# A change to a kernel

A Trainium2 kernel in raw Bass. Each change is traced through the code before it is run; then its result is given, and at the end why.

## The inputs

From the reference program:

~~~python
kernel_name = 'mk_gnn_resnorm_d2_gnn_r16_554ca6'
~~~

The reference program's inputs, by name, type and shape:

~~~text
x: float32 [6250, 256]
src: int32 [100000]
dst: int32 [100000]
edge_type_3: int32 [100000]
node_type_4: int32 [6250]
L0_gnn_W: float32 [256, 256]
L1_gnn_W_Q: float32 [3, 4, 8, 32, 32]
L1_gnn_W_K: float32 [3, 4, 8, 32, 32]
L1_gnn_W_V: float32 [3, 4, 8, 32, 32]
L1_gnn_W_E: float32 [3, 3, 8, 32, 32]
L1_gnn_mu: float32 [3, 8, 3]
L1_gnn_Wo: float32 [3, 256, 256]
L1_gnn_bo: float32 [3, 256]
L1_gnn_ln1_g: float32 [3, 256]
L1_gnn_ln1_b: float32 [3, 256]
L1_gnn_ln2_g: float32 [3, 256]
L1_gnn_ln2_b: float32 [3, 256]
L1_gnn_w1: float32 [3, 256, 1024]
L1_gnn_b1: float32 [3, 1024]
L1_gnn_w2: float32 [3, 1024, 256]
L1_gnn_b2: float32 [3, 256]
L1_gnn_out_g: float32 [256]
L1_gnn_out_b: float32 [256]
~~~

## The kernel

This version passes the check below. Parts that the changes do not touch are left out, as marked.

~~~python
import concourse.bass as bass
from concourse import mybir
from contextlib import ExitStack
F32 = mybir.dt.float32
I32 = mybir.dt.int32
BF16 = mybir.dt.bfloat16
ALU = mybir.AluOpType
ACT = mybir.ActivationFunctionType
AX = mybir.AxisListType
PE_ENGINE = mybir.EngineType.PE
DVE_ENGINE = mybir.EngineType.DVE
P = 128
N, E, D = 6250, 100000, 256
LAYERS, HEADS, HD = 3, 8, 32
NODE_TYPES, EDGE_TYPES = 4, 3
HIDDEN = 4 * D
WINDOWS = 50
# ... lines 18 to 22 left out
BLOCK = 8
# ... lines 24 to 33 left out
EPS = 1e-5
# ... lines 35 to 37 left out
UROW = D + HEADS
# ... lines 39 to 44 left out
def need(eng, sem, value):
    if isinstance(value, int) and value <= 0:
        return
    eng.wait_ge(sem, value)
def need_apart(eng, sem, value):
    if isinstance(value, int) and value <= 0:
        return
    eng.wait_ge(sem, value)
    eng.nop(nofuse=True)
# ... lines 54 to 58 left out
    _, words = nc.values_load_multi_w_load_instructions(
        row[0:1, bass.ds(start, count)], [engine],
        skip_runtime_bounds_check_because="windows are clamped to 0..WINDOWS-1 where they are computed")
    return words
RSQRT_SIGNALS = 11
SEED = 0x5F3759DF
def reciprocal_sqrt(v, value, root, bits, half, done, count):
    at = [count]
# ... lines 67 to 72 left out
    for _ in range(3):
# ... lines 74 to 88 left out
        turned = ctx.enter_context(nc.semaphore("const_turned"))
# ... lines 90 to 92 left out
            def _(sp):
                sp.wait_ge(cleared, 1)
                sp.dma_start(type_rows[0:whole, :],
                             g.node_type[0:whole * P].rearrange("(w p) -> w p", p=P)).then_inc(loaded, 16)
                sp.dma_start(type_rows[whole:whole + 1, 0:N - whole * P],
                             g.node_type[whole * P:N].rearrange("(w p) -> w p", w=1)).then_inc(loaded, 16)
            @block.tensor
            def _(t):
                t.wait_ge(made, 6)
                t.wait_ge(masks, 3)
                t.transpose(g.ps[:, 0, 0:WINDOWS], type_rows_f[:], g.ident[0:WINDOWS, 0:WINDOWS]).then_inc(turned, 1)
# ... lines 104 to 139 left out
        def sb(name, shape, dt=F32):
            return ctx.enter_context(nc.sbuf_tensor(name, shape, dt))
        def sem(name):
            s = ctx.enter_context(nc.semaphore(name))
            sems.append(s)
            return s
# ... lines 146 to 166 left out
        loaded, pad_set, vec, turned, columned, hot_ready, hot_used = (
            sem("ix_loaded"), sem("ix_pad"), sem("ix_vec"), sem("ix_turned"), sem("ix_columned"),
            sem("ix_hot"), sem("ix_hot_used"))
        parted, counted, deg_ready, diag_ready, spread, pick_ready, picked, evac, stored, idx_ready = (
            sem("ix_parted"), sem("ix_counted"), sem("ix_deg"), sem("ix_diag"), sem("ix_spread"),
            sem("ix_pick"), sem("ix_picked"), sem("ix_evac"), sem("ix_stored"), sem("ix_idx"))
        ps = g.ps
# ... lines 174 to 367 left out
def block_records(nc, g):
    QUAD = 4
    TURNS = BLOCKS // QUAD
    with ExitStack() as ctx:
        def sb(name, shape, dt=F32):
            return ctx.enter_context(nc.sbuf_tensor(name, shape, dt))
        def sem(name):
            s = ctx.enter_context(nc.semaphore(name))
            sems.append(s)
            return s
# ... lines 378 to 384 left out
        keyed, turned, copied, ends_ready, crossed, vec, rec_ready, stored, rec_free = (
            sem("br_keyed"), sem("br_turned"), sem("br_copied"), sem("br_ends"), sem("br_crossed"),
            sem("br_vec"), sem("br_rec"), sem("br_stored"), sem("br_free"))
        with nc.Block() as block:
            @block.sync
            def _(sp):
                sp.sem_inc(rec_free, 1)
                with sp.Fori(0, TURNS) as i:
                    sp.wait_ge(rec_ready, i + 1)
                    sp.dma_start(g.rec_d[bass.ds(QUAD * i, QUAD)].rearrange("b p r -> p b r"), rec[:]).then_inc(stored, 16)
                    sp.wait_ge(stored, 16 * i + 16)
                    sp.sem_inc(rec_free, 1)
# ... lines 397 to 408 left out
            def _(act):
                with act.Fori(0, TURNS) as i:
                    act.wait_ge(turned, i + 1)
                    act.copy(kt[:], g.ps[:, 0, :].rearrange("p (q e) -> p q e", q=QUAD)).then_inc(copied, 1)
# ... lines 413 to 461 left out
def gcn_edges(nc, g):
    with ExitStack() as ctx:
        def sb(name, shape, dt=F32):
            return ctx.enter_context(nc.sbuf_tensor(name, shape, dt))
        def sem(name):
            s = ctx.enter_context(nc.semaphore(name))
            sems.append(s)
            return s
        sems = []
        rows = sb("gc_rows", [P, 2 * RING, D])
# ... lines 472 to 478 left out
        dist_ready, hot_ready, summed, added = sem("gc_dist_ready"), sem("gc_hot_ready"), sem("gc_summed"), sem("gc_added")
# ... lines 480 to 558 left out
def scale_nodes(nc, g):
    with ExitStack() as ctx:
        x = ctx.enter_context(nc.sbuf_tensor("sn_x", [P, 2, D], F32))
        xs = ctx.enter_context(nc.sbuf_tensor("sn_xs", [P, 2, D], F32))
        loaded = [ctx.enter_context(nc.semaphore(f"sn_loaded{b}")) for b in range(2)]
        stored = [ctx.enter_context(nc.semaphore(f"sn_stored{b}")) for b in range(2)]
        scaled = ctx.enter_context(nc.semaphore("sn_scaled"))
        TURNS = WINDOWS // 2
        with nc.Block() as block:
            @block.sync
            def _(sp):
                def load(i):
                    for b in range(2):
                        need(sp, scaled, 2 * i + b - 1)
                        sp.dma_start(x[:, b, :], g.x_d[bass.ds(P * (2 * i + b), P), :]).then_inc(loaded[b], 16)
                load(0)
                with sp.Fori(1, TURNS) as i:
                    load(i)
            @block.vector
            def _(v):
                def scale(i):
                    for b in range(2):
                        factor = g.dis[:, bass.ds(2 * i + b, 1)]
                        v.wait_ge(loaded[b], 16 * i + 16)
                        need(v, stored[b], 16 * i)
                        v.tensor_scalar(xs[:, b, :], x[:, b, :], factor, None,
                                        ALU.mult).then_inc(scaled, 1)
                scale(0)
                with v.Fori(1, TURNS) as i:
                    scale(i)
            @block.scalar
            def _(act):
                def store(i):
                    for b in range(2):
                        act.wait_ge(scaled, 2 * i + b + 1)
                        act.dma_start(g.xs_d[bass.ds(P * (2 * i + b), P), :], xs[:, b, :]).then_inc(stored[b], 16)
                store(0)
                with act.Fori(1, TURNS) as i:
                    store(i)
# ... lines 598 to 603 stand in the diff
            return ctx.enter_context(nc.sbuf_tensor(name, shape, dt))
        def sem(name):
            s = ctx.enter_context(nc.semaphore(name))
            sems.append(s)
# ... lines 608 to 716 stand in the diff
        def sb(name, shape, dt=F32):
            return ctx.enter_context(nc.sbuf_tensor(name, shape, dt))
        def sem(name):
            s = ctx.enter_context(nc.semaphore(name))
            sems.append(s)
            return s
        sems = []
        wk = sb("pj_wk", [P, HEADS, HD])
        wkt = sb("pj_wkt", [HD, HEADS, P])
# ... lines 726 to 733 left out
        w_in, kt_turned, kt_copied, w_mixed, mu_scaled, w_ready = (
            sem("pj_w_in"), sem("pj_kt_turned"), sem("pj_kt_copied"), sem("pj_w_mixed"), sem("pj_mu_scaled"),
            sem("pj_w_ready"))
        x_in = [sem(f"pj_x_in{b}") for b in range(2)]
        stored = [sem(f"pj_stored{b}") for b in range(2)]
        masked, turned, copied, mixed, out_v, out_k, out_q = (
            sem("pj_masked"), sem("pj_turned"), sem("pj_copied"), sem("pj_mixed"), sem("pj_out_v"), sem("pj_out_k"),
            sem("pj_out_q"))
        TURNS = WINDOWS // 2
        ps = g.ps
# ... lines 744 to 758 left out
                def store(i):
                    for b in range(2):
                        n = 2 * i + b
                        sp.wait_ge(out_k, n + 1)
                        rows = g.tab_d[:, bass.ds(P * n, P), :].rearrange("t p c -> p t c")
                        sp.dma_start(rows[:, :, 0:D], ks[:, b].rearrange("p t h e -> p t (h e)")).then_inc(stored[b], 16)
                        sp.dma_start(rows[:, :, D:ROW],
                                     vs[:, b].rearrange("p h e -> p (h e)")[:, None, :]
                                     .to_broadcast([P, EDGE_TYPES, D])).then_inc(stored[b], 16)
# ... lines 768 to 783 left out
                def turn(n, b):
                    t.wait_ge(masked, n + 1)
                    need(t, copied, n)
                    for h in range(HEADS):
                        tr = t.transpose(ps[:, h // 4, (h % 4) * P:(h % 4 + 1) * P],
                                         xm[:, b, h].rearrange("p t d -> p (t d)"), g.ident[:])
                    tr.then_inc(turned, 1)
                def mix(n, b):
                    t.wait_ge(copied, n + 1)
                    need(t, out_v, 3 * (n - 1))
                    need(t, out_k, n - 1)
                    for k, heads in enumerate(BANK_HEADS):
                        for h in heads:
                            mm = t.matmul(bank(b, k)[:, h - heads[0]], xmt[:, b, h, :], w[:, h], start=True, stop=True)
                    mm.then_inc(mixed, 1)
# ... lines 799 to 810 left out
                def load(i, b):
                    need(act, masked, 2 * i + b - 1)
                    act.dma_start(x[:, b, :], g.x_d[bass.ds(P * (2 * i + b), P), :]).then_inc(x_in[b], 16)
# ... lines 814 to 817 left out
                def copy(n, b):
                    act.wait_ge(turned, n + 1)
                    need(act, mixed, n - 1)
                    act.copy(xmt[:, b].rearrange("p (k h) n -> p k (h n)", k=2), ps[:, 0:2, :]).then_inc(copied, 1)
# ... lines 822 to 832 left out
                def turn(i, more=True):
                    copy(2 * i, 0)
                    if more:
                        load(i + 1, 0)
                    out(i - 1, 1)
                    copy(2 * i + 1, 1)
                    if more:
                        load(i + 1, 1)
                    out(i, 0)
# ... lines 842 to 894 left out
SOFT_TURN, SOFT_CROSS, SOFT_OUT, SOFT_RESCALE = 2, 3, 4, 7
def attention_edges(nc, g, layer):
    with ExitStack() as ctx:
        def sb(name, shape, dt=F32):
            return ctx.enter_context(nc.sbuf_tensor(name, shape, dt))
        def sem(name):
            s = ctx.enter_context(nc.semaphore(name))
            sems.append(s)
            return s
# ... lines 904 to 922 left out
        fade = sb("at_fade", [P, 2, HEADS])
# ... lines 924 to 926 left out
        before = PASS_LANDED * (layer + 1)
        (dist_ready, hot_ready, turned, copied, q_ready, multiplied, scored, weighed, summed, added) = (
            sem("at_dist_ready"), sem("at_hot_ready"), sem("at_turned"), sem("at_copied"), sem("at_q_ready"),
            sem("at_multiplied"), sem("at_scored"), sem("at_weighed"), sem("at_summed"), sem("at_added"))
        (scores_turned, soft, ends_ready, crossed, less_ready, less_turned, faded, weights_ready, rescaled) = (
            sem("at_scores_turned"), sem("at_soft"), sem("at_ends_ready"), sem("at_crossed"),
            sem("at_less_ready"), sem("at_less_turned"), sem("at_faded"),
            sem("at_weights_ready"), sem("at_rescaled"))
        ps = g.ps
        TURN_BANK, Q_BANK, SUM_BANK, SOFT_BANK = 0, 2, 4, 6
# ... lines 937 to 945 left out
        def soft_block(i, k, stage):
            if k % BLOCK != stage:
                return None
            b = 2 * i + k // BLOCK - 1
            if isinstance(b, int) and not 0 <= b < BLOCKS:
                return None
            return b, (k // BLOCK - 1) % 2
        with nc.Block() as block:
# ... lines 954 to 1011 left out
                def turn(i):
                    steps(i, lambda k, at: emit(k, at, i))
# ... lines 1014 to 1061 left out
                def turn(i):
                    windows = []
                    steps(i, lambda k, at: emit(k, at, i, windows))
# ... lines 1065 to 1069 left out
            def _(v):
                def emit(k, at, i, windows):
# ... lines 1072 to 1088 left out
                    if weigh_now:
# ... lines 1090 to 1093 left out
                        values = kv[:, 2 * slot:2 * slot + 2, D:ROW].rearrange("p j (h e) -> p j h e", h=HEADS)
# ... lines 1095 to 1097 left out
                    if maxima:
                        b, par = maxima
                        v.wait_ge(scores_turned, b + 1)
                        v.wait_ge(rec_in[par], 8 * (b - par) + 16)
                        need(v, crossed, b)
                        v.tensor_tensor(ends[:, CROSS - 1:CROSS], g.tile_hot[:, TILES - 1:TILES],
                                        ends_max[:, 1 - par, 1:2], ALU.mult)
                        v.tensor_scalar(floor[:], ps[:, SOFT_BANK + par, SCORES_T], FLOOR, None, ALU.max).then_inc(soft, 1)
                    if across:
# ... lines 1107 to 1112 stand in the diff
                        v.wait_ge(multiplied, n + 1)
                        if u == 0:
                            need(v, scores_turned, 2 * turn + par - 1)
                        v.tensor_reduce(score[:, par, 2 * u:2 * u + 2, :],
                                        kv[:, 2 * slot:2 * slot + 2, 0:D].rearrange("p j (h e) -> p j h e", h=HEADS),
                                        AX.X, ALU.add).then_inc(scored, 1)
                    if k == 0:
                        windows.extend(load_words(nc, g.window_rows[0:1, g.shifts.index(LAG_ADD)], DVE_ENGINE, RING * i, RING))
                    if maxima:
                        b, par = maxima
                        v.wait_ge(soft, 8 * b + 2)
                        v.tensor_tensor_scan(run[:], rec[:, par, REC_PEN:REC_PEN + P], floor[:], 0.0, ALU.add,
                                             ALU.max).then_inc(soft, 1)
                    if across:
                        b, par = across
                        v.wait_ge(soft, 8 * b + 6)
                        v.tensor_tensor(fall[:], ps[:, SOFT_BANK + par, P + CROSS - 1:P + CROSS], ends_max[:, par, 0:1],
                                        ALU.subtract).then_inc(soft, 1)
# ... lines 1131 to 1144 stand in the diff
                        keep = g.keep[:, bass.ds(n, 1)]
                        v.wait_ge(summed, n + 1)
                        need(v, added, n)
                        if slot % BLOCK == 0:
                            v.wait_ge(rescaled, 2 * turn + slot // BLOCK + 1)
                        v.scalar_tensor_tensor(out=rows, in0=rows, scalar=keep,
                                               in1=ps[:, SUM_BANK + slot % 2, 0:UROW], op0=ALU.mult, op1=ALU.add).then_inc(added, 1)
                    if maxima:
                        b, par = maxima
# ... lines 1154 to 1161 left out
                    if across:
                        b, par = across
# ... lines 1164 to 1171 left out
                        v.tensor_tensor(less[:], ps[:, SOFT_BANK + par, SCORES_T], top_all[:], ALU.subtract).then_inc(less_ready, 1)
                def turn(i):
                    windows = []
                    steps(i, lambda k, at: emit(k, at, i, windows))
                v.memset(ends_max[:], 0.0).then_inc(soft, 1)
                v.wait_ge(soft, 1)
                turn(0)
                with v.Fori(1, ROUNDS) as i:
# ... lines 1180 to 1212 stand in the diff
            return ctx.enter_context(nc.sbuf_tensor(name, shape, dt))
        def sem(name):
            s = ctx.enter_context(nc.semaphore(name))
            sems.append(s)
            return s
# ... lines 1218 to 1224 left out
        rows = sb("an_rows", [P, 6, D])
# ... lines 1226 to 1229 left out
        at = sb("an_at", [P, 2, 2, P])
        xb = sb("an_xb", [P, 2, 2, D])
        y = sb("an_y", [P, 2, D])
        yn = sb("an_yn", [P, 2, D])
        yg = sb("an_yg", [P, 2, D])
        zn = sb("an_zn", [P, 2, D])
        zg = sb("an_zg", [P, 2, D])
        scratch = NormTiles(sb, "an")
        x1 = sb("an_x1", [P, 2, 2, D])
        x1b = sb("an_x1b", [P, 2, 2, D])
# ... lines 1240 to 1242 left out
        w_in = sem("an_w_in")
        x_in = [sem(f"an_x_in{b}") for b in range(2)]
        stored = [sem(f"an_stored{b}") for b in range(2)]
        (b1_turned, b1_copied, shared, averaged, a_turned, a_copied, attended, vec1, x1_ready, x1_turned, x1_copied,
         hidden, activated, fed, vec2, normed, x_biased, x1_biased, gained) = (
            sem("an_b1_turned"), sem("an_b1_copied"), sem("an_shared"), sem("an_averaged"), sem("an_a_turned"),
# ... lines 1249 to 1271 stand in the diff
                sp.dma_start(wo[:], g.wo[bass.ds(layer, 1)].rearrange("a (c k) n -> k (a c) n", c=2)).then_inc(w_in, 16)
                for k, dram in enumerate((g.bo, g.ln1_g, g.ln1_b, g.b2, g.ln2_g, g.ln2_b)):
                    sp.dma_start(rows[:, k, :], dram[bass.ds(layer, 1), :].to_broadcast([P, D])).then_inc(w_in, 16)
                sp.dma_start(b1_row[:], g.b1[bass.ds(layer, 1)].rearrange("a (c k) -> (a c) k", c=HC)).then_inc(w_in, 16)
                sp.dma_start(w1[:], g.w1[bass.ds(layer, 1)].rearrange("a (c k) n -> k (a c) n", c=2)).then_inc(w_in, 16)
                sp.dma_start(w2[:], g.w2[bass.ds(layer, 1)].rearrange("a (c k) n -> k (a c) n", c=HC)).then_inc(w_in, 16)
                def emit(n, b, i):
                    if real(n):
                        need(sp, x_biased, n - 1)
                        sp.dma_start(x[:, b], g.x_d[bass.ds(2 * P * n, 2 * P), :].rearrange("(a p) c -> p a c", a=2)).then_inc(x_in[b], 16)
                    if real(n - 2):
# ... lines 1283 to 1289 stand in the diff
            def _(t):
                t.wait_ge(w_in, 16 * 10)
                t.transpose(ps[:, 2, 0:HC], b1_row[:], g.ident[0:HC, 0:HC]).then_inc(b1_turned, 1)
                t.wait_ge(b1_copied, 1)
                def emit(n, b, i):
                    if real(n):
                        t.wait_ge(averaged, n + 1)
                        need(t, a_copied, n)
                        for q in range(4):
                            tr = t.transpose(ps[:, 0, q * P:(q + 1) * P], a[:, b, q // 2, (q % 2) * P:(q % 2 + 1) * P], g.ident[:])
                        tr.then_inc(a_turned, 1)
                    if real(n - 2):
                        t.wait_ge(activated, HC * (n - 1))
                        need(t, vec2, CHAIN2 * (n - 3) + 1)
                        for w in range(2):
                            for c in range(HC):
                                mm = t.matmul(ps[:, 7, w * D:(w + 1) * D], ht[:, c, w * P:(w + 1) * P], w2[:, c, :],
                                              start=c == 0, stop=c == HC - 1)
                        mm.then_inc(fed, 1)
                    if real(n - 1):
                        t.wait_ge(x1_ready, n)
                        need(t, x1_copied, n - 1)
                        for c in range(2):
                            for w in range(2):
                                q = 2 * c + w
                                tr = t.transpose(ps[:, 2, q * P:(q + 1) * P], x1[:, 1 - b, w, c * P:(c + 1) * P], g.ident[:])
                        tr.then_inc(x1_turned, 1)
                    if real(n):
                        t.wait_ge(a_copied, n + 1)
                        need(t, vec1, CHAIN1 * (n - 1) + 1)
                        for w in range(2):
                            for c in range(2):
                                mm = t.matmul(ps[:, 1, w * D:(w + 1) * D], at[:, w, c, :], wo[:, c, :], start=c == 0, stop=c == 1)
                        mm.then_inc(attended, 1)
                    if real(n - 1):
                        t.wait_ge(x1_copied, n)
                        for f in range(HC):
                            if f % 2 == 0:
                                need(t, activated, HC * (n - 2) + f + 2)
                            for c in range(2):
                                mm = t.matmul(ps[:, 3 + f // 2, (f % 2) * 2 * P:(f % 2 + 1) * 2 * P],
# ... lines 1331 to 1337 stand in the diff
                act.copy(b1[:], ps[:, 2, 0:HC]).then_inc(b1_copied, 1)
                act.wait_ge(b1_copied, 1)
                def emit(n, b, i):
                    if real(n):
                        act.wait_ge(a_turned, n + 1)
                        need(act, attended, n)
                        act.copy(at[:].rearrange("p w c n -> p (w c n)"), ps[:, 0, :]).then_inc(a_copied, 1)
                    if real(n - 1):
                        act.wait_ge(x1_turned, n)
                        need(act, hidden, HC * (n - 1))
                        act.copy(x1t[:].rearrange("p c w n -> p (c w n)"), ps[:, 2, :]).then_inc(x1_copied, 1)
                        need(act, fed, n - 1)
                        for f in range(HC):
# ... lines 1351 to 1357 stand in the diff
                def emit(n, b, i):
                    if real(n):
                        pool.wait_ge(x_in[b], 16 * i + 16)
                        need(pool, vec1, CHAIN1 * (n - 2) + 1)
                        nc.gpsimd.tensor_tensor(xb[:, b], x[:, b], both(rows[:, BO]), ALU.add).then_inc(x_biased, 1)
                    if real(n - 2):
                        need(pool, normed, n - 2)
                        pool.wait_ge(vec2, CHAIN2 * (n - 1))
                        nc.gpsimd.tensor_tensor(zg[:], zn[:], both(rows[:, LN2_G]), ALU.mult).then_inc(gained, 1)
                        pool.wait_ge(gained, n - 1)
                        need(pool, stored[b], 16 * (i - 1))
                        nc.gpsimd.tensor_tensor(out[:, b], zg[:], both(rows[:, LN2_B]), ALU.add).then_inc(normed, 1)
# ... lines 1370 to 1376 stand in the diff
                def average(n, b):
                    sums = g.sums[:, bass.ds(2 * UROW * n, 2 * UROW)].rearrange("p (w c) -> p w c", w=2)
                    need(v, a_turned, n - 1)
                    v.tensor_scalar(some[:, b], sums[:, :, D:UROW], SOFT_EPS, None, ALU.add).then_inc(shared, 1)
# ... lines 1381 to 1383 left out
                    v.tensor_tensor(a[:, b].rearrange("p w (h e) -> p w h e", h=HEADS),
                                    sums[:, :, 0:D].rearrange("p w (h e) -> p w h e", h=HEADS),
                                    part[:, b, :, :, None].to_broadcast([P, 2, HEADS, HD]), ALU.mult).then_inc(averaged, 1)
                average(0, 0)
                def emit(n, b, i):
                    if real(n + 1):
                        average(n + 1, 1 - b)
                    if real(n - 2):
                        v.wait_ge(fed, n - 1)
                        v.wait_ge(x1_biased, n - 1)
                        count = CHAIN2 * (n - 2)
                        v.tensor_tensor(y[:], ps[:, 7, :].rearrange("p (w c) -> p w c", w=2), x1b[:, b], ALU.add).then_inc(vec2, 1)
                        v.wait_ge(vec2, count + 1)
                        need(v, gained, n - 2)
                        layer_norm(v, y, scratch, zn, vec2, count + 1)
                    if real(n):
                        v.wait_ge(attended, n + 1)
                        v.wait_ge(x_biased, n + 1)
                        count = CHAIN1 * n
                        v.tensor_tensor(y[:], ps[:, 1, :].rearrange("p (w c) -> p w c", w=2), xb[:, b], ALU.add).then_inc(vec1, 1)
                        v.wait_ge(vec1, count + 1)
                        layer_norm(v, y, scratch, yn, vec1, count + 1)
# ... lines 1406 to 1412 stand in the diff
        def sb(name, shape, dt=F32):
            return ctx.enter_context(nc.sbuf_tensor(name, shape, dt))
        def sem(name):
            s = ctx.enter_context(nc.semaphore(name))
# ... lines 1417 to 1486 stand in the diff
          "L1_gnn_ln2_b", "L1_gnn_w1", "L1_gnn_b1", "L1_gnn_w2", "L1_gnn_b2", "L1_gnn_out_g", "L1_gnn_out_b"]
def gnn_kernel(nc, ins, out):
    g = Shared()
# ... lines 1490 to 1492 left out
    def dram(name, shape, dt=F32):
        return nc.dram_tensor(name, shape, dt, kind="Internal").ap()
    g.x_d = dram("x_state", (NPAD, D))
    g.x1_d = dram("x_first", (NPAD, D))
# ... lines 1497 to 1500 left out
    with ExitStack() as ctx:
        def sb(name, shape, dt=F32):
            return ctx.enter_context(nc.sbuf_tensor(name, shape, dt))
        g.ps = ctx.enter_context(nc.psum_tensor("ps", [P, 8, 512], F32))
        g.ident = sb("ident", [P, P])
        g.iota = sb("iota", [P, P])
        g.ones = sb("ones", [P, P])
        g.zeros = sb("zeros", [P, D])
# ... lines 1509 to 1512 left out
        g.dis = sb("dis", [P, WINDOWS])
# ... lines 1514 to 1516 left out
        g.sums = sb("sums", [P, (WINDOWS + 1) * UROW])
        g.landed = [ctx.enter_context(nc.semaphore(f"landed{k}")) for k in range(RING)]
        constants(nc, g)
        with nc.sbuf_tensor("before", [P, BLOCKS], F32) as g.before, \
# ... lines 1521 to 1548 left out
~~~

## The check

Each version is built for the chip and then run in the instruction-level simulator with its race detector on. The run must end, and the outputs must be finite and agree with the reference within bounds. A version can fail by a data race, a semaphore race, a deadlock, NaN or inf, wrong values, a read of memory that it has not written, or a refusal by the build. The simulator fills memory that was never written with NaN and refuses most reads of bytes that still belong to an earlier tile.

## Change 1, to the kernel above

~~~diff
--- before.py
+++ after.py
@@ -598,6 +598,49 @@
                 for b in range(2):
                     act.wait_ge(stored[b], 16 * TURNS)
         end_phase(nc, loaded + stored + [scaled])
+class NormTiles:
+    def __init__(self, sb, name):
+        self.stat = sb(name + "_stat", [P, 2, 6])
+        self.mom = sb(name + "_mom", [P, 2, 2])
+        self.var = sb(name + "_var", [P, 2])
+        self.rstd = sb(name + "_rstd", [P, 2])
+        self.bits = sb(name + "_bits", [P, 2], I32)
+        self.half = sb(name + "_half", [P, 2])
+NORM_SIGNALS = 4 + RSQRT_SIGNALS
+def layer_norm(v, y, s, out, done, count):
+    for a in range(2):
+        d = v.bn_stats(s.stat[:, a, :], y[:, a, :])
+    d.then_inc(done, 1)
+    need_apart(v, done, count + 1)
+    for a in range(2):
+        d = v.bn_aggr(s.mom[:, a, :], s.stat[:, a, :])
+    d.then_inc(done, 1)
+    v.wait_ge(done, count + 2)
+    v.tensor_scalar(s.var[:], s.mom[:, :, 1], EPS, None, ALU.add).then_inc(done, 1)
+    v.wait_ge(done, count + 3)
+    reciprocal_sqrt(v, s.var[:], s.rstd[:], s.bits[:], s.half[:], done, count + 3)
+    for a in range(2):
+        d = v.tensor_scalar(out[:, a, :], y[:, a, :], s.mom[:, a, 0:1], s.rstd[:, a:a + 1], ALU.subtract, ALU.mult)
+    d.then_inc(done, 1)
+    v.wait_ge(done, count + NORM_SIGNALS)
+def both(vector):
+    return vector[:, None, :].to_broadcast([P, 2, D])
+STEPS = WINDOWS // 2
+assert STEPS % 2 == 1
+def real(m):
+    return not isinstance(m, int) or 0 <= m < STEPS
+def node_steps(eng, emit):
+    def turn(i):
+        for b in range(2):
+            emit(2 * i + b, b, i)
+    turn(0)
+    turn(1)
+    with eng.Fori(2, STEPS // 2) as i:
+        turn(i)
+    turn(STEPS // 2)
+    turn(STEPS // 2 + 1)
+def two_windows(dram, n):
+    return dram[bass.ds(2 * P * n, 2 * P), :].rearrange("(a p) c -> p a c", a=2)
 def gcn_nodes(nc, g):
     with ExitStack() as ctx:
         def sb(name, shape, dt=F32):
@@ -608,109 +651,80 @@
             return s
         sems = []
         w = sb("gn_w", [P, 2, D])
-        x = sb("gn_x", [P, 2, D])
-        a = sb("gn_a", [P, 2, D])
+        x = sb("gn_x", [P, 2, 2, D])
+        a = sb("gn_a", [P, 2, 2, D])
         at = sb("gn_at", [P, 2, 2, P])
         y = sb("gn_y", [P, 2, D])
-        stat = sb("gn_stat", [P, 2, 6])
-        mom = sb("gn_mom", [P, 2, 2])
-        rstd = sb("gn_rstd", [P, 2, 1])
-        var = sb("gn_var", [P, 1])
-        bits = sb("gn_bits", [P, 1], I32)
-        half = sb("gn_half", [P, 1])
-        out = sb("gn_out", [P, 2, D])
+        scratch = NormTiles(sb, "gn")
+        out = sb("gn_out", [P, 2, 2, D])
         w_in = sem("gn_w_in")
         x_in = [sem(f"gn_x_in{b}") for b in range(2)]
         stored = [sem(f"gn_stored{b}") for b in range(2)]
-        scaled, turned, copied, mixed, vec, normed = (
-            sem("gn_scaled"), sem("gn_turned"), sem("gn_copied"), sem("gn_mixed"), sem("gn_vec"), sem("gn_normed"))
-        TURNS = WINDOWS // 2
+        scaled, turned, copied, mixed, vec = (
+            sem("gn_scaled"), sem("gn_turned"), sem("gn_copied"), sem("gn_mixed"), sem("gn_vec"))
+        VEC = 1 + NORM_SIGNALS
         ps = g.ps
         with nc.Block() as block:
             @block.sync
             def _(sp):
                 sp.dma_start(w[:], g.gcn_w.rearrange("(c k) n -> k c n", c=2)).then_inc(w_in, 16)
-                def load(i):
-                    for b in range(2):
-                        need(sp, normed, 2 * i + b - 1)
-                        sp.dma_start(x[:, b, :], g.x_d[bass.ds(P * (2 * i + b), P), :]).then_inc(x_in[b], 16)
-                load(0)
-                with sp.Fori(1, TURNS) as i:
-                    load(i)
+                def emit(n, b, i):
+                    if real(n):
+                        need(sp, vec, VEC * (n - 2) + 1)
+                        sp.dma_start(x[:, b], two_windows(g.x_d, n)).then_inc(x_in[b], 16)
+                node_steps(sp, emit)
+            @block.gpsimd
+            def _(pool):
+                def emit(n, b, i):
+                    if real(n):
+                        sums = g.sums[:, bass.ds(2 * UROW * n, 2 * UROW)].rearrange("p (w c) -> p w c", w=2)
+                        factor = g.dis[:, bass.ds(2 * n, 2)]
+                        need_apart(pool, turned, n - 1)
+                        nc.gpsimd.tensor_tensor(a[:, b], sums[:, :, 0:D], factor[:, :, None].to_broadcast([P, 2, D]),
+                                                ALU.mult).then_inc(scaled, 1)
+                node_steps(pool, emit)
             @block.tensor
             def _(t):
                 t.wait_ge(w_in, 16)
-                def mix(i):
-                    for b in range(2):
-                        n = 2 * i + b
+                def emit(n, b, i):
+                    if real(n):
                         t.wait_ge(scaled, n + 1)
-                        need(t, copied, n - 1)
-                        for c in range(2):
-                            tr = t.transpose(ps[:, b, c * P:(c + 1) * P], a[:, b, c * P:(c + 1) * P], g.ident[:])
+                        need(t, copied, n)
+                        for q in range(4):
+                            tr = t.transpose(ps[:, 0, q * P:(q + 1) * P], a[:, b, q // 2, (q % 2) * P:(q % 2 + 1) * P], g.ident[:])
                         tr.then_inc(turned, 1)
                         t.wait_ge(copied, n + 1)
-                        need(t, normed, n - 1)
-                        for c in range(2):
-                            mm = t.matmul(ps[:, 2 + b, 0:D], at[:, b, c, :], w[:, c, :], start=c == 0, stop=c == 1)
+                        need(t, vec, VEC * (n - 2) + 1)
+                        for k in range(2):
+                            for c in range(2):
+                                mm = t.matmul(ps[:, 1 + b, k * D:(k + 1) * D], at[:, k, c, :], w[:, c, :], start=c == 0, stop=c == 1)
                         mm.then_inc(mixed, 1)
-                mix(0)
-                with t.Fori(1, TURNS) as i:
-                    mix(i)
+                node_steps(t, emit)
             @block.scalar
             def _(act):
-                def copy(i):
-                    for b in range(2):
-                        n = 2 * i + b
+                def emit(n, b, i):
+                    if real(n):
                         act.wait_ge(turned, n + 1)
-                        need(act, mixed, n - 1)
-                        act.copy(at[:, b], ps[:, b, 0:D].rearrange("p (c n) -> p c n", c=2)).then_inc(copied, 1)
-                        if not (isinstance(n, int) and n == 0):
-                            store(n - 1, 1 - b)
-                def store(n, b):
-                    act.wait_ge(normed, n + 1)
-                    for dram in (g.x_d, g.x1_d):
-                        act.dma_start(dram[bass.ds(P * n, P), :], out[:, b, :]).then_inc(stored[b], 16)
-                copy(0)
-                with act.Fori(1, TURNS) as i:
-                    copy(i)
-                store(WINDOWS - 1, 1)
-                for b in range(2):
-                    act.wait_ge(stored[b], 32 * TURNS)
+                        need(act, mixed, n)
+                        act.copy(at[:].rearrange("p w c n -> p (w c n)"), ps[:, 0, :]).then_inc(copied, 1)
+                    if real(n - 1):
+                        act.wait_ge(vec, VEC * n)
+                        for dram in (g.x_d, g.x1_d):
+                            act.dma_start(two_windows(dram, n - 1), out[:, 1 - b]).then_inc(stored[1 - b], 16)
+                node_steps(act, emit)
+                act.wait_ge(stored[0], 32 * ((STEPS + 1) // 2))
+                act.wait_ge(stored[1], 32 * (STEPS // 2))
             @block.vector
             def _(v):
-                def scale(n, b):
-                    sums, factor = g.sums[:, bass.ds(UROW * n, D)], g.dis[:, bass.ds(n, 1)]
-                    need(v, turned, n - 1)
-                    v.tensor_scalar(a[:, b, :], sums, factor, None,
-                                    ALU.mult).then_inc(scaled, 1)
-                def norm(i, b):
-                    n = 2 * i + b
-                    v.wait_ge(mixed, n + 1)
-                    v.wait_ge(x_in[b], 16 * i + 16)
-                    count = (4 + RSQRT_SIGNALS) * n
-                    v.tensor_tensor(y[:, b, :], ps[:, 2 + b, 0:D], x[:, b, :], ALU.add).then_inc(vec, 1)
-                    v.wait_ge(vec, count + 1)
-                    v.bn_stats(stat[:, b, :], y[:, b, :]).then_inc(vec, 1)
-                    need_apart(v, vec, count + 2)
-                    v.bn_aggr(mom[:, b, :], stat[:, b, :]).then_inc(vec, 1)
-                    v.wait_ge(vec, count + 3)
-                    v.tensor_scalar(var[:], mom[:, b, 1:2], EPS, None, ALU.add).then_inc(vec, 1)
-                    v.wait_ge(vec, count + 4)
-                    reciprocal_sqrt(v, var[:], rstd[:, b, :], bits[:], half[:], vec, count + 4)
-                    need(v, stored[b], 32 * i)
-                    v.tensor_scalar(out[:, b, :], y[:, b, :], mom[:, b, 0:1], rstd[:, b, :], ALU.subtract,
-                                    ALU.mult).then_inc(normed, 1)
-                def turn(i, more=True):
-                    scale(2 * i + 1, 1)
-                    norm(i, 0)
-                    if more:
-                        scale(2 * i + 2, 0)
-                    norm(i, 1)
-                scale(0, 0)
-                turn(0)
-                with v.Fori(1, TURNS - 1) as i:
-                    turn(i)
-                turn(TURNS - 1, more=False)
+                def emit(n, b, i):
+                    if real(n):
+                        v.wait_ge(mixed, n + 1)
+                        v.wait_ge(x_in[b], 16 * i + 16)
+                        v.tensor_tensor(y[:], ps[:, 1 + b, :].rearrange("p (w c) -> p w c", w=2), x[:, b], ALU.add).then_inc(vec, 1)
+                        v.wait_ge(vec, VEC * n + 1)
+                        need(v, stored[b], 32 * i)
+                        layer_norm(v, y, scratch, out[:, b], vec, VEC * n + 1)
+                node_steps(v, emit)
         end_phase(nc, sems)
 def project(nc, g, layer):
     with ExitStack() as ctx:
@@ -1107,6 +1121,14 @@
                         b, par = across
                         v.wait_ge(soft, 8 * b + 5)
                         v.tensor_reduce(ends_max[:, par, :], seen[:], AX.X, ALU.max).then_inc(soft, 1)
+                    if blk := soft_block(i, k, SOFT_RESCALE):
+                        b, par = blk
+                        values = g.sums[:, bass.ds(windows[k - 1] * UROW, D)].rearrange("p (h e) -> p h e", h=HEADS)
+                        weights = g.sums[:, bass.ds(windows[k - 1] * UROW + D, HEADS)]
+                        v.wait_ge(faded, b + 1)
+                        need(v, added, BLOCK * b)
+                        v.tensor_tensor(values, values, fade[:, par, :, None].to_broadcast([P, HEADS, HD]), ALU.mult)
+                        v.tensor_tensor(weights, weights, fade[:, par, :], ALU.mult).then_inc(rescaled, 1)
                     if score_now:
                         n, slot, turn = score_now
                         par, u = divmod(slot, BLOCK)
@@ -1131,14 +1153,6 @@
                         v.scalar_tensor_tensor(out=top_first[:], in0=rec[:, par, REC_FIRST:REC_FIRST + P],
                                                scalar=ends_max[:, par, 0:1], in1=top[:], op0=ALU.add,
                                                op1=ALU.max).then_inc(soft, 1)
-                    if blk := soft_block(i, k, SOFT_RESCALE):
-                        b, par = blk
-                        values = g.sums[:, bass.ds(windows[k - 1] * UROW, D)].rearrange("p (h e) -> p h e", h=HEADS)
-                        weights = g.sums[:, bass.ds(windows[k - 1] * UROW + D, HEADS)]
-                        v.wait_ge(faded, b + 1)
-                        need(v, added, BLOCK * b)
-                        v.tensor_tensor(values, values, fade[:, par, :, None].to_broadcast([P, HEADS, HD]), ALU.mult)
-                        v.tensor_tensor(weights, weights, fade[:, par, :], ALU.mult).then_inc(rescaled, 1)
                     if add_now:
                         n, slot, turn = add_now
                         rows = g.sums[:, bass.ds(windows[k] * UROW, UROW)]
@@ -1180,33 +1194,6 @@
                     turn(i)
                 turn(ROUNDS)
         end_phase(nc, sems)
-class NormTiles:
-    def __init__(self, sb, name):
-        self.stat = sb(name + "_stat", [P, 2, 6])
-        self.mom = sb(name + "_mom", [P, 2, 2])
-        self.var = sb(name + "_var", [P, 2])
-        self.rstd = sb(name + "_rstd", [P, 2])
-        self.bits = sb(name + "_bits", [P, 2], I32)
-        self.half = sb(name + "_half", [P, 2])
-NORM_SIGNALS = 4 + RSQRT_SIGNALS
-def layer_norm(v, y, s, out, done, count):
-    for a in range(2):
-        d = v.bn_stats(s.stat[:, a, :], y[:, a, :])
-    d.then_inc(done, 1)
-    need_apart(v, done, count + 1)
-    for a in range(2):
-        d = v.bn_aggr(s.mom[:, a, :], s.stat[:, a, :])
-    d.then_inc(done, 1)
-    v.wait_ge(done, count + 2)
-    v.tensor_scalar(s.var[:], s.mom[:, :, 1], EPS, None, ALU.add).then_inc(done, 1)
-    v.wait_ge(done, count + 3)
-    reciprocal_sqrt(v, s.var[:], s.rstd[:], s.bits[:], s.half[:], done, count + 3)
-    for a in range(2):
-        d = v.tensor_scalar(out[:, a, :], y[:, a, :], s.mom[:, a, 0:1], s.rstd[:, a:a + 1], ALU.subtract, ALU.mult)
-    d.then_inc(done, 1)
-    v.wait_ge(done, count + NORM_SIGNALS)
-def both(vector):
-    return vector[:, None, :].to_broadcast([P, 2, D])
 def attention_nodes(nc, g, layer):
     with ExitStack() as ctx:
         def sb(name, shape, dt=F32):
@@ -1249,23 +1236,10 @@
             sem("an_a_copied"), sem("an_attended"), sem("an_vec1"), sem("an_x1_ready"), sem("an_x1_turned"),
             sem("an_x1_copied"), sem("an_hidden"), sem("an_activated"), sem("an_fed"), sem("an_vec2"), sem("an_normed"),
             sem("an_x_biased"), sem("an_x1_biased"), sem("an_gained"))
-        STEPS = WINDOWS // 2
         CHAIN1 = 2 + NORM_SIGNALS
         CHAIN2 = 1 + NORM_SIGNALS
         BO, LN1_G, LN1_B, B2, LN2_G, LN2_B = range(6)
         ps = g.ps
-        def turns(eng, emit):
-            def turn(i):
-                for b in range(2):
-                    emit(2 * i + b, b, i)
-            turn(0)
-            turn(1)
-            with eng.Fori(2, STEPS // 2) as i:
-                turn(i)
-            turn(STEPS // 2)
-            turn(STEPS // 2 + 1)
-        def real(m):
-            return not isinstance(m, int) or 0 <= m < STEPS
         with nc.Block() as block:
             @block.sync
             def _(sp):
@@ -1283,7 +1257,7 @@
                         sp.wait_ge(normed, n - 1)
                         sp.dma_start(g.x_d[bass.ds(2 * P * (n - 2), 2 * P), :].rearrange("(a p) c -> p a c", a=2),
                                      out[:, b]).then_inc(stored[b], 16)
-                turns(sp, emit)
+                node_steps(sp, emit)
                 sp.wait_ge(stored[0], 16 * ((STEPS + 1) // 2))
                 sp.wait_ge(stored[1], 16 * (STEPS // 2))
             @block.tensor
@@ -1331,7 +1305,7 @@
                                               w1[:, c, f * P:(f + 1) * P], x1t[:, c].rearrange("p w n -> p (w n)"),
                                               start=c == 0, stop=c == 1)
                             mm.then_inc(hidden, 1)
-                turns(t, emit)
+                node_steps(t, emit)
             @block.scalar
             def _(act):
                 act.wait_ge(b1_turned, 1)
@@ -1351,7 +1325,7 @@
                             act.wait_ge(hidden, HC * (n - 1) + (f | 1) + 1)
                             act.activation(ht[:, f, :], ps[:, 3 + f // 2, (f % 2) * 2 * P:(f % 2 + 1) * 2 * P], ACT.Gelu,
                                            bias=b1[:, f:f + 1]).then_inc(activated, 1)
-                turns(act, emit)
+                node_steps(act, emit)
             @block.gpsimd
             def _(pool):
                 pool.wait_ge(w_in, 16 * 10)
@@ -1370,7 +1344,7 @@
                     if real(n):
                         pool.wait_ge(x1_ready, n + 1)
                         nc.gpsimd.tensor_tensor(x1b[:, b], x1[:, b], both(rows[:, B2]), ALU.add).then_inc(x1_biased, 1)
-                turns(pool, emit)
+                node_steps(pool, emit)
             @block.vector
             def _(v):
                 v.wait_ge(w_in, 16 * 10)
@@ -1406,7 +1380,7 @@
                         v.tensor_tensor(yg[:], yn[:], both(rows[:, LN1_G]), ALU.mult).then_inc(vec1, 1)
                         v.wait_ge(vec1, count + CHAIN1)
                         v.tensor_tensor(x1[:, b], yg[:], both(rows[:, LN1_B]), ALU.add).then_inc(x1_ready, 1)
-                turns(v, emit)
+                node_steps(v, emit)
         end_phase(nc, sems)
 def last_norms(nc, g):
     with ExitStack() as ctx:
@@ -1417,70 +1391,115 @@
             sems.append(s)
             return s
         sems = []
+        LAG = 2
         rows = sb("ln_rows", [P, 2, D])
         x = sb("ln_x", [P, 2, 2, D])
         x1 = sb("ln_x1", [P, 2, 2, D])
         yn = sb("ln_yn", [P, 2, D])
         yg = sb("ln_yg", [P, 2, D])
-        yb = sb("ln_yb", [P, 2, D])
-        z = sb("ln_z", [P, 2, D])
-        scratch = NormTiles(sb, "ln")
+        x1b = sb("ln_x1b", [P, 2, D])
+        z = sb("ln_z", [P, 2, 2, D])
+        stat = sb("ln_stat", [P, 4, 6])
+        mom = sb("ln_mom", [P, 4, 2])
+        var = sb("ln_var", [P, 4])
+        bits = sb("ln_bits", [P, 4], I32)
+        half = sb("ln_half", [P, 4])
+        rstd = sb("ln_rstd", [P, 2, 4])
+        shift = sb("ln_shift", [P, 2, 4])
         out = sb("ln_out", [P, 2, 2, D])
-        w_in, vec = sem("ln_w_in"), sem("ln_vec")
+        w_in, vec, normed, gained, shifted, summed, final = (
+            sem("ln_w_in"), sem("ln_vec"), sem("ln_normed"), sem("ln_gained"), sem("ln_shifted"), sem("ln_summed"),
+            sem("ln_final"))
         x_in = [sem(f"ln_x_in{b}") for b in range(2)]
+        x1_in = [sem(f"ln_x1_in{b}") for b in range(2)]
         stored = [sem(f"ln_stored{b}") for b in range(2)]
-        STEPS = WINDOWS // 2
-        VEC = 2 * NORM_SIGNALS + 3
+        VEC = 4 + RSQRT_SIGNALS
         left = N - 2 * P * (STEPS - 1)
         assert left <= P
+        def alive(n):
+            return not isinstance(n, int) or n < STEPS + LAG
         with nc.Block() as block:
             @block.sync
             def _(sp):
                 sp.dma_start(rows[:, 0, :], g.out_g.rearrange("(a d) -> a d", a=1).to_broadcast([P, D])).then_inc(w_in, 16)
                 sp.dma_start(rows[:, 1, :], g.out_b.rearrange("(a d) -> a d", a=1).to_broadcast([P, D])).then_inc(w_in, 16)
-                def load(n, b):
-                    need(sp, vec, VEC * (n - 1))
-                    for dram, dest in ((g.x_d, x), (g.x1_d, x1)):
-                        sp.dma_start(dest[:, b], dram[bass.ds(2 * P * n, 2 * P), :].rearrange("(a p) c -> p a c", a=2)).then_inc(x_in[b], 16)
-                load(0, 0)
-                load(1, 1)
-                with sp.Fori(1, STEPS // 2) as i:
-                    load(2 * i, 0)
-                    load(2 * i + 1, 1)
-                load(STEPS - 1, 0)
+                def emit(n, b, i):
+                    if real(n):
+                        need(sp, normed, n - 1)
+                        sp.dma_start(x[:, b], two_windows(g.x_d, n)).then_inc(x_in[b], 16)
+                        need(sp, shifted, n - 1)
+                        sp.dma_start(x1[:, b], two_windows(g.x1_d, n)).then_inc(x1_in[b], 16)
+                node_steps(sp, emit)
+            @block.vector
+            def _(v):
+                v.memset(stat[:], 0.0).then_inc(vec, 1)
+                v.wait_ge(vec, 1)
+                def emit(n, b, i):
+                    if not alive(n):
+                        return
+                    if real(n):
+                        v.wait_ge(x_in[b], 16 * i + 16)
+                        for k in range(2):
+                            d = v.bn_stats(stat[:, k, :], x[:, b, k, :])
+                    if real(n - LAG):
+                        v.wait_ge(summed, n - LAG + 1)
+                        for k in range(2):
+                            d = v.bn_stats(stat[:, 2 + k, :], z[:, b, k, :])
+                    d.then_inc(vec, 1)
+                    count = VEC * n + 1
+                    need_apart(v, vec, count + 1)
+                    for k in range(4):
+                        d = v.bn_aggr(mom[:, k, :], stat[:, k, :])
+                    d.then_inc(vec, 1)
+                    v.wait_ge(vec, count + 2)
+                    v.tensor_scalar(var[:], mom[:, :, 1], EPS, None, ALU.add).then_inc(vec, 1)
+                    v.wait_ge(vec, count + 3)
+                    need(v, normed, min(n - 1, STEPS) if isinstance(n, int) else n - 1)
+                    need(v, final, n - 1 - LAG)
+                    reciprocal_sqrt(v, var[:], rstd[:, b], bits[:], half[:], vec, count + 3)
+                    v.scalar_tensor_tensor(out=shift[:, b], in0=mom[:, :, 0], scalar=-1.0, in1=rstd[:, b],
+                                           op0=ALU.mult, op1=ALU.mult).then_inc(vec, 1)
+                node_steps(v, emit)
             @block.scalar
             def _(act):
-                with act.Fori(0, STEPS // 2) as i:
-                    for b in range(2):
-                        n = 2 * i + b
-                        act.wait_ge(vec, VEC * n + VEC)
-                        act.dma_start(g.out[bass.ds(2 * P * n, 2 * P), :].rearrange("(a p) c -> p a c", a=2),
-                                      out[:, b]).then_inc(stored[b], 16)
-                act.wait_ge(vec, VEC * STEPS)
-                act.dma_start(g.out[N - left:N, :], out[0:left, 0, 0, :]).then_inc(stored[0], 16)
+                def emit(n, b, i):
+                    if not alive(n):
+                        return
+                    act.wait_ge(vec, VEC * (n + 1) + 1)
+                    if real(n):
+                        need(act, gained, n)
+                        for k in range(2):
+                            d = act.activation(yn[:, k, :], x[:, b, k, :], ACT.Identity, bias=shift[:, b, k:k + 1],
+                                               scale=rstd[:, b, k:k + 1])
+                        d.then_inc(normed, 1)
+                    if real(n - LAG):
+                        need(act, stored[b], 16 * (i - 1))
+                        for k in range(2):
+                            d = act.activation(out[:, b, k, :], z[:, b, k, :], ACT.Identity, bias=shift[:, b, 2 + k:3 + k],
+                                               scale=rstd[:, b, 2 + k:3 + k])
+                        d.then_inc(final, 1)
+                        act.wait_ge(final, n - LAG + 1)
+                        if isinstance(n, int) and n - LAG == STEPS - 1:
+                            act.dma_start(g.out[N - left:N, :], out[0:left, b, 0, :]).then_inc(stored[b], 16)
+                        else:
+                            act.dma_start(two_windows(g.out, n - LAG), out[:, b]).then_inc(stored[b], 16)
+                node_steps(act, emit)
                 act.wait_ge(stored[0], 16 * ((STEPS + 1) // 2))
                 act.wait_ge(stored[1], 16 * (STEPS // 2))
-            @block.vector
-            def _(v):
-                v.wait_ge(w_in, 32)
-                def norm(i, b):
-                    count = VEC * (2 * i + b)
-                    v.wait_ge(x_in[b], 32 * i + 32)
-                    layer_norm(v, x[:, b], scratch, yn, vec, count)
-                    v.tensor_tensor(yg[:], yn[:], both(rows[:, 0]), ALU.mult).then_inc(vec, 1)
-                    v.wait_ge(vec, count + NORM_SIGNALS + 1)
-                    v.tensor_tensor(yb[:], yg[:], both(rows[:, 1]), ALU.add).then_inc(vec, 1)
-                    v.wait_ge(vec, count + NORM_SIGNALS + 2)
-                    v.tensor_tensor(z[:], yb[:], x1[:, b], ALU.add).then_inc(vec, 1)
-                    v.wait_ge(vec, count + NORM_SIGNALS + 3)
-                    need(v, stored[b], 16 * i)
-                    layer_norm(v, z, scratch, out[:, b], vec, count + NORM_SIGNALS + 3)
-                norm(0, 0)
-                norm(0, 1)
-                with v.Fori(1, STEPS // 2) as i:
-                    norm(i, 0)
-                    norm(i, 1)
-                norm(STEPS // 2, 0)
+            @block.gpsimd
+            def _(pool):
+                pool.wait_ge(w_in, 32)
+                def emit(n, b, i):
+                    if real(n):
+                        pool.wait_ge(x1_in[b], 16 * i + 16)
+                        need(pool, summed, n)
+                        nc.gpsimd.tensor_tensor(x1b[:], x1[:, b], both(rows[:, 1]), ALU.add).then_inc(shifted, 1)
+                        pool.wait_ge(normed, n + 1)
+                        nc.gpsimd.tensor_tensor(yg[:], yn[:], both(rows[:, 0]), ALU.mult).then_inc(gained, 1)
+                        pool.wait_ge(shifted, n + 1)
+                        pool.wait_ge(gained, n + 1)
+                        nc.gpsimd.tensor_tensor(z[:, b], yg[:], x1b[:], ALU.add).then_inc(summed, 1)
+                node_steps(pool, emit)
         end_phase(nc, sems)
 INPUTS = ["x", "src", "dst", "edge_type_3", "node_type_4", "L0_gnn_W", "L1_gnn_W_Q", "L1_gnn_W_K", "L1_gnn_W_V",
           "L1_gnn_W_E", "L1_gnn_mu", "L1_gnn_Wo", "L1_gnn_bo", "L1_gnn_ln1_g", "L1_gnn_ln1_b", "L1_gnn_ln2_g",
~~~

### Trace

1. The hunks in order.
 - Helpers (`NormTiles`, `layer_norm`, `both`) move ahead of `gcn_nodes`, beside new module-level `STEPS` = 25, `real`, `node_steps` and `two_windows`.
 - `gcn_nodes` takes two windows a step. `a`, `x` and `out` get two slots, `y` and `at` have one; PSUM bank 0 holds transposes and banks 1 and 2 products; the scale moves to GpSimd; `normed` is replaced by `vec` with VEC = 16.
 - `attention_edges` moves the rescale block ahead of the score block (`faded`, `added`, `rescaled`, `g.sums`).
 - `attention_nodes` drops its local helpers and calls `node_steps`.
 - `last_norms` becomes a pipeline over four engines: `z`, `out`, `rstd` and `shift` have two slots; `yn`, `yg`, `x1b`, `stat` and `mom` one. Its semaphores are `w_in`, `vec` (VEC = 15), `normed`, `gained`, `shifted`, `summed`, `final`, `x_in`, `x1_in` and `stored`.

2. Loop helper. `turn(0)` and `turn(1)` give n = 0..3, `Fori(2, 12)` gives 4..23, `turn(12)` gives 24 and 25, and `turn(13)` gives 26 and 27. Literal n above 24 is dropped by `real`. In the loop `real(n - 2)` is always true and n is at least 4, so no step is invented. The body is the removed `turns`, and `attention_nodes` uses the same names. This closes.

3. `gcn_nodes`, PE and ACT. Does bank 0 get overwritten under the ACT copy? For n = 1 PE has `need(t, copied, n)`, so copied >= 1 precedes the transposes. Block q = 2w + c lands in the order `at` has, "p w c n". ACT rewrites `at` after `need(act, mixed, n)`, when the products of n - 1 are done. Products go to bank 1 + b after vec >= 16(n - 2) + 1, the signal of the add that read this bank. In one bank the k = 1 group starts after the k = 0 group is complete; the Trainium skill's PSUM page says a first matmul clears status bits and leaves data, so the k = 0 result stays. It closes.

4. `gcn_nodes`, the other engines. GpSimd writes `a[:, b]` after turned >= n - 1, the transposes of n - 2; its operands are all SBUF, so the ban on PSUM is kept. The load of x waits for the add of n - 2. A vector step emits 1 + 15 = 16 signals: the add, stats, aggregate, epsilon, eleven and the result. ACT waits for 16n before it stores n - 1. Can that hold up step n - 1? Its copy was issued earlier on ACT, so `mixed` can reach n. For n = 4 the output slot 0 needs stored[0] >= 64, two steps of two DMAs. The end waits are 32 * 13 and 32 * 12. Row 256 * 24 + 256 = 6400 is the last. `y` and the scratch are protected by the wait that ends `layer_norm`. No fault here.

5. Rescale move. At k = 7, is `windows[k - 1]` loaded? `windows.extend` runs at k == 0 in the same turn, so yes. The adds of earlier tiles stand earlier in the vector stream, so `need(v, added, BLOCK * b)` can be met. The add that consumes `rescaled` comes later in the step. `par` and `n` are assigned afresh in the score block. Whether `faded` depends on this step's `scored` lies in the left-out PE and ACT lines; the printed lines show no such cycle.

6. `last_norms`, vector counts. The memset gives vec = 1. A step gives 3 + 11 + 1 = 15, so ACT's `VEC * (n + 1) + 1` is exact: 16 at n = 0 and 406 at n = 26. Reuse of `mom` and `stat` is protected by need_apart at count + 1 and the wait at count + 2. For `rstd[:, b]` at n = 4, normed >= 3 and final >= 1 cover the ACT reads of step 2. At n = 26 the bound is min(25, 25), which is reachable. It closes.

7. Zero statistics. At n = 0 and 1 `stat[:, 2:4]` holds zeros from the memset, and bn_aggr takes them with a zero count. Does that give 0/0? The Trainium skill does not say what bn_aggr does there. ACT at those steps reads only columns 0 and 1, so no output receives the value. A NaN on the way remains possible and is left unresolved.

8. Single buffers. `yn` is rewritten after `need(act, gained, n)`, when yg of n - 1 has read it. `yg` and `x1b` are rewritten after `need(pool, summed, n)`. Loads of x and x1 wait for normed >= n - 1 and shifted >= n - 1. `out[:, b]` waits for stored[b] >= 16(i - 1); at n = 4 that is 16, the store of result 0. These close.

9. The `z` slots. GpSimd at step n writes `z[:, b]`. That slot is read two steps later, at n + 2 with the same b, by two engines: VectorE through `bn_stats(stat[:, 2 + k, :], z[:, b, k, :])` and ACT through `act.activation(out[:, b, k, :], z[:, b, k, :], ...)`. GpSimd writes the same slot again in its own step n + 2. What orders the reads before that write?
 Take n = 2, b = 0. ACT waits for vec >= 46, issues the two yn activations with `d.then_inc(normed, 1)` (normed = 3), then reads z[:, 0] for result 0 and raises `final`. GpSimd waits for x1_in[0] >= 32, summed >= 2, normed >= 3, shifted >= 3 and gained >= 3, then writes z[:, 0].
 The VectorE read is covered: vec 46 comes after it, and ACT waits for vec before raising normed. The ACT read is not covered: it comes after normed = 3 in ACT's stream.

10. Does another path carry it? `gained` and `shifted` are raised by GpSimd itself. `summed` is GpSimd's own too. `x1_in[0]` comes from a load gated by normed and shifted, never by `final`. Only VectorE (`need(v, final, n - 1 - LAG)`) and ACT wait on `final`. VectorE's wait at n = 2 asks for final >= -1 and is skipped; at n = 4 it asks for 1, the read made at step 2, and reaches GpSimd through vec and normed of step 4, too late for the write at step 2. At n = 4 GpSimd's write needs result 2's read, final = 3, and only final >= 1 is implied. Each step from 2 to 24 repeats it.

11. Could timing hide it? ACT may also stall before the read in `need(act, stored[b], 16 * (i - 1))`, so the GpSimd write can come first. The architecture page of the Trainium skill says engines run in parallel and synchronize only through semaphores. In the usual schedule the yg multiply delays GpSimd, but that is no order, so the pair is unordered on every schedule.

12. Weighing. The `z` overwrite is certain from the printed lines: a write by GpSimd and a read by ACT of the same SBUF slot with no semaphore between them. The zero-count aggregate is earlier in time but rests on unstated instruction behaviour. The other places close, except for the left-out `faded` lines. The forecast is a data race in `last_norms` on `z`.

Verdict before the run: it fails with a data race (chance of passing: 6 in 100).

### Result

The version produced NaN or inf.

~~~text
NonfiniteError: ln_mom has 256 nan elements, 50%
~~~

## Trying a fix

Step 7 raised this fault but left it open: the 256 NaN, 50%, match `mom[:, 2:4, 1]` within the 512 values of `mom[:, :, 1]`. The repair needs nonzero counts in the idle statistics; `1.0` supplies them. Steps 9 and 10's `z` overwrite also needs a `final` wait.

~~~diff
--- before.py
+++ after.py
@@ -1433,5 +1433,5 @@
             @block.vector
             def _(v):
-                v.memset(stat[:], 0.0).then_inc(vec, 1)
+                v.memset(stat[:], 1.0).then_inc(vec, 1)
                 v.wait_ge(vec, 1)
                 def emit(n, b, i):
@@ -1499,4 +1499,5 @@
                         pool.wait_ge(shifted, n + 1)
                         pool.wait_ge(gained, n + 1)
+                        need(pool, final, n - 1)
                         nc.gpsimd.tensor_tensor(z[:, b], yg[:], x1b[:], ALU.add).then_inc(summed, 1)
                 node_steps(pool, emit)
~~~

Statistics filled with ones should aggregate to a finite mean and variance, and no output uses them. The new wait makes GpSimd at step n follow ACT's read of result n - 2. ACT needs `summed` >= n - 1 through `vec` and `gained` >= n, both raised by GpSimd before its `z` write at step n, so no cycle arises. The NaN stopped the run early, so a later race could still appear; the printed waits show none. Chance of passing: 84 in 100.

The patched version passed the check.

The run confirms that the two hunks together pass; neither was run alone, so the `final` wait is not proven by a run, and the patched version was not run on a chip. The seed cures the NaN. The wait holds GpSimd's `z` write, and what follows it in GpSimd's stream, until ACT's read of result n - 2 is done. "The repair needs nonzero counts" is too strong: skipping the idle records' aggregates would also do, provided that `mom[:, 2:4]` is given finite values first. Otherwise `mom[:, :, 1]` would read bytes that still belong to an earlier tile, a read that the simulator refuses.

## Why change 1 failed

A statistics record must come from data, or at least hold a valid nonzero count, before `bn_aggr` turns it into a mean and a variance that a later instruction reads. The rule rests on the message and the passing run with a seed of ones; that the count is the deciding part of the record is inferred. Before the change, `layer_norm` ran `bn_stats` on both records ahead of every aggregate.

The `z` overwrite has its own rule: before a slot is written again, the write must be ordered after every other engine's read of it, by a wait on that reader's signal or through a later signal, as `normed` does for VectorE's read. Before the change VectorE both wrote and read `z`, with waits on `vec` between.

On a chip the outcome of the zero seed is unclear: ACT at n = 0 and 1 reads only columns 0 and 1, so a NaN in columns 2 and 3 would be overwritten before use.

The trace in hindsight. Step 7 was the place: it asked "Does that give 0/0?" and left it unresolved, and step 12 ranked it below the `z` race although it is met at n = 0, before any `z` write. The zero seed, the loop over four aggregates and the check's words "NaN or inf" were printed; a mean or a variance over a count of zero is undefined, so NaN was the thing to expect in the check.

The race of steps 9 to 11 holds from the code: ACT's read of `z[:, b]` follows its `normed` signal, and no GpSimd wait covers `final`. No run reported it, since the NaN stopped the version first. The patched version adds `need(pool, final, n - 1)`; for n = 2 this asks final >= 1, result 0's read, as needed.

Step 10's statement that n = 4 needs final = 3 is right as a count of results 0 to 2. Its statement that only final >= 1 is implied there is false: ACT waits for final >= 2 at step 3 before it raises normed at step 4, so 2 is implied, which is still one short.

To carry over. When a pipeline's first steps aggregate statistics records not yet produced, check that the seed is a valid record with a nonzero count or that those records and their results are left out, and rank a NaN on the first step ahead of a later race.
